# A change to a kernel

A Trainium2 kernel in raw Bass. Each change is traced through the code before it is run; then its result is given, and at the end why.

## The inputs

From the reference program:

~~~python
kernel_name = 'mk_dlrm_tower_d1_rec_r8_f8fbd5'
~~~

The reference program's inputs, by name, type and shape:

~~~text
r_dense_x: float32 [512, 128]
ids: int32 [512, 26]
tbl_0: float32 [1000, 128]
tbl_1: float32 [1250, 128]
tbl_2: float32 [12500, 128]
tbl_3: float32 [125000, 128]
tbl_4: float32 [1250, 128]
tbl_5: float32 [1000, 128]
tbl_6: float32 [1250, 128]
tbl_7: float32 [1250, 128]
tbl_8: float32 [1000, 128]
tbl_9: float32 [12500, 128]
tbl_10: float32 [1250, 128]
tbl_11: float32 [12500, 128]
tbl_12: float32 [1000, 128]
tbl_13: float32 [12500, 128]
tbl_14: float32 [12500, 128]
tbl_15: float32 [1000, 128]
tbl_16: float32 [12500, 128]
tbl_17: float32 [12500, 128]
tbl_18: float32 [12500, 128]
tbl_19: float32 [1000, 128]
tbl_20: float32 [1250, 128]
tbl_21: float32 [1000, 128]
tbl_22: float32 [1250, 128]
tbl_23: float32 [1250, 128]
tbl_24: float32 [1000, 128]
tbl_25: float32 [1250, 128]
W_top1: float32 [479, 512]
b_top1: float32 [512]
W_top2: float32 [512, 256]
b_top2: float32 [256]
W_top3: float32 [256, 1]
~~~

## The kernel

This version passes the check below. Lines that stand in the diff are not repeated here, as marked.

~~~python
# ... lines 1 to 4 stand in the diff
F32R = mybir.dt.float32r
I32 = mybir.dt.int32
ALU = mybir.AluOpType
ACT = mybir.ActivationFunctionType
P = 128
B, D = 512, 128
FIELDS = 26
VECS = FIELDS + 1
QUAD = 32
TILES = B // P
PICKED = [0, 5, 8, 12, 15, 19, 21, 24]
SMALL = 1000
ROWS_EACH = 8
PADDED = P * ROWS_EACH
# ... lines 19 to 59 stand in the diff
            return ctx.enter_context(nc.sbuf_tensor(name, shape, dt))
        def pb(name, shape):
            return ctx.enter_context(nc.psum_tensor(name, shape, F32))
        def sem(name):
            return ctx.enter_context(nc.semaphore(name))
        row_no = sb("row_no", [P, ROWS_EACH])
        neg_row = sb("neg_row", [P, ROWS_EACH])
        ids_i = sb("ids_i", [K, B], I32)
        ids_r = sb("ids_r", [K, B], F32R)
        pick = sb("pick", [K, K, P], F32R)
        off = sb("off", [P, 2, B])
        tbl = sb("tbl", [P, K, ROWS_EACH, D])
        hot = sb("hot", [P, 2, ROWS_EACH, B], F32R)
        part = sb("part", [P, 2, 2, ROWS_EACH, D], F32R)
        ident = sb("ident", [P, P])
        idx = sb("idx", [P, TILES, FIELDS], I32)
# ... lines 76 to 81 stand in the diff
        w3_sb = sb("w3_sb", [P, N2])
        b1_sb = sb("b1_sb", [P, C1])
        b2_sb = sb("b2_sb", [1, N2])
        ones = sb("ones", [1, P])
        h1 = sb("h1", [P, C1, P])
# ... lines 87 to 101 stand in the diff
            return hid[:, c % 2, c // 2, :]
        s_no = sem("row_no_ready")
        s_zero = sem("ident_zeroed")
        s_ident = sem("ident_ready")
        s_ones = sem("ones_ready")
# ... lines 107 to 114 stand in the diff
        s_off = sem("distance_ready")
        s_last = sem("last_one_hots_ready")
        s_hi = sem("high_part_ready")
        s_lo = sem("low_part_ready")
        s_look = sem("looked_up")
        s_found = sem("found_copied")
        s_idx = sem("idx_in")
# ... lines 122 to 127 stand in the diff
        s_pool = sem("pool_passed")
        s_warm = sem("warmed_up")
        s_tr = [sem(f"transposed_in_bank_{i}") for i in range(TP)]
        s_xt = [sem(f"bank_{i}_in_xt") for i in range(TP)]
        s_pad = sem("pad_zeroed")
        s_gram = sem("gram_ready")
        s_main_a = sem("main_rows_copied_act")
        s_main_v = sem("main_rows_copied_dve")
        s_za = sem("z_copied_act")
        s_zv = sem("z_copied_dve")
        s_l1 = sem("layer1_ready")
        s_h1 = sem("h1_ready")
        s_l2 = sem("layer2_ready")
# ... lines 141 to 194 stand in the diff
                sp.dma_start(tbl[:, k], picked_tables[k].rearrange("(p c) d -> p c d", c=ROWS_EACH)
                             ).then_inc(s_tbl[k], 16)
# ... lines 197 to 203 stand in the diff
                sp.dma_start(to[:, :], small).then_inc(s_small, 16)
            sp.wait_ge(s_pad, 1)
            n = 0
            for q, r, rows_each, js in SPARES:
                m = rows_each * js
                sp.dma_start(zt[QUAD * q + r:QUAD * q + r + rows_each, 0:js, :, :].rearrange("i j t b -> i j (t b)"),
                             x_t[n:n + m].rearrange("(i j) b -> i j b", j=js)).then_inc(s_spare, 16)
                n += m
# ... lines 212 to 217 stand in the diff
        @block.gpsimd
        def _(pool):
            pool.memset(ident[:, :], 0.0).then_inc(s_zero, 1)
            pool.wait_ge(s_zero, 1)
            pool.affine_select(out=ident[:, :], in_=ident[:, :], compare_op=ALU.not_equal, fill=1.0,
                               base=0, pattern=[[-1, P]], channel_multiplier=1).then_inc(s_ident, 1)
            pool.iota(row_no[:, :], [[1, ROWS_EACH]], base=0, channel_multiplier=ROWS_EACH,
                      allow_small_or_imprecise_dtypes=True).then_inc(s_no, 1)
            pool.iota(neg_row[:, :], [[-1, ROWS_EACH]], base=0, channel_multiplier=-ROWS_EACH,
                      allow_small_or_imprecise_dtypes=True).then_inc(s_no, 1)
            pool.wait_ge(s_idx, 16)
            for t in range(TILES):
                for k, blk in enumerate(BLOCKS):
# ... lines 231 to 243 stand in the diff
                return act.activation(dst, src, ACT.Copy)
            def high_part(k):
                act.wait_ge(s_tbl[k], 16)
                if k >= 2:
# ... lines 248 to 298 stand in the diff
                for c in chunks:
# ... lines 300 to 317 stand in the diff
        def _(dve):
            dve.memset(ones[:, :], 1.0).then_inc(s_ones, 1)
            dve.memset(zt[:, :, :, :], 0.0).then_inc(s_pad, 1)
            dve.wait_ge(s_ident, 1)
            dve.tensor_copy(pick[:, :, :], ident[0:K, 0:K].rearrange("a (b o) -> a b o", o=1).to_broadcast([K, K, P])
                            ).then_inc(s_pick, 1)
            dve.wait_ge(s_no, 2)
            def low_quarter(k, n):
                here = slice(n * ROWS_EACH // QUARTERS, (n + 1) * ROWS_EACH // QUARTERS)
                dve.wait_ge(s_hi, 2 * k + 1 + n // 2)
# ... lines 328 to 340 stand in the diff
                        n += 1
# ... lines 342 to 382 stand in the diff
                    pe.wait_ge(s_found, k - 1)
                for n in range(2):
                    for c in range(ROWS_EACH):
# ... lines 386 to 392 stand in the diff
                        last = pe.matmul(lookup_bank(k), part[:, i, n, c, :], hot[:, i, c, :],
                                         start=n == 0 and c == 0, stop=n == 1 and c == ROWS_EACH - 1)
                last.then_inc(s_look, 1)
            def transposes(t, k):
                i, n = place(t, k)
                pe.wait_ge(s_rows[t % 2][k], gathers[k] * (t // 2 + 1))
# ... lines 399 to 421 stand in the diff
                    last = pe.matmul(chunk(c), w1_sb[:, j, P * c:P * (c + 1)], zt[:, j, t, :],
                                     start=j == 0 and (t < LAST or c < 2), stop=j == STEPS - 1, skip_group_check=True)
# ... lines 424 to 436 stand in the diff
            last.then_inc(s_warm, 1)
# ... lines 438 to 542 stand in the diff
        for j in range(i + 1, VECS):
            row[i, j] = len(row)
    pairs = len(row)
    out = [[pairs + D] * STEPS for _ in range(P)]
    def pair(a, b):
        return row[min(ORDER[a], ORDER[b]), max(ORDER[a], ORDER[b])]
    for q in range(GROUP):
        for j in range(STEPS):
            v = EARLY_COLS + EARLY * q + j if j < EARLY else LATE_COLS + LATE * q + j - EARLY
            for r in range(v):
# ... lines 553 to 560 stand in the diff
            for j in range(js):
                out[QUAD * q + r][j] = pairs + n
                n += 1
    return out
def kernel(**inputs):
    import numpy as np
    import concourse.bacc as bacc
    from concourse.bass_utils import run_bass_kernel_spmd as run
    nc = bacc.Bacc("TRN2", target_bir_lowering=False, num_devices=1)
    arrays = {}
    def give(name, a):
        arrays[name] = np.ascontiguousarray(a)
# ... lines 573 to 583 stand in the diff
        give("b1", np.asarray(inputs["b_top1"]).reshape(C1, P).T),
        give("w2", inputs["W_top2"]),
        give("b2", np.asarray(inputs["b_top2"]).reshape(1, N2)),
        give("w3", np.asarray(inputs["W_top3"]).reshape(1, N2)),
    ]
    out = nc.dram_tensor("y", (B, 1), F32, kind="ExternalOutput").ap()
    build(nc, *args, out)
    return run(nc, [arrays], core_ids=[0]).results[0]["y"]
~~~

## The check

Each version is built for the chip and then run in the instruction-level simulator with its race detector on. The run must end, and the outputs must be finite and agree with the reference within bounds. A version can fail by a data race, a semaphore race, a deadlock, NaN or inf, wrong values, a read of memory that it has not written, or a refusal by the build. The simulator fills memory that was never written with NaN and refuses most reads of bytes that still belong to an earlier tile.

## Change 1, to the kernel above

~~~diff
--- before.py
+++ after.py
@@ -1,4 +1,5 @@
 from contextlib import ExitStack
+from functools import partial
 import concourse.bass as bass
 from concourse import mybir
 F32 = mybir.dt.float32
@@ -19,41 +20,45 @@
 HALF = ROWS_EACH // 2
 QUARTERS = 4
 K = len(PICKED)
-BY_ACT = [2, 1, 2, 1, 2, 1, 2, 1]
-BY_DVE = [ROWS_EACH - n for n in BY_ACT]
-SQUARES = [sum(BY_ACT[:k]) for k in range(K + 1)]
+BY_ACT = 2
+BY_DVE = ROWS_EACH - BY_ACT
 GATHERED = [f for f in range(FIELDS) if f not in PICKED]
-ORDER = [FIELDS] + PICKED + GATHERED
 AHEAD = K + 1
-DUPS = QUAD - (VECS - 1)
+FRONT = 5
+ORDER = [FIELDS] + PICKED[:FRONT - 1] + GATHERED[:2] + PICKED[FRONT - 1:] + GATHERED[2:]
+PAIR = (FRONT, FRONT + 1)
+DUPS = FRONT
 SLOTS = DUPS + VECS
 COLS = VECS - 1
 GROUP = P // QUAD
-GROUPS = P // GROUP
-PIECE = 4
-PIECES = GROUPS // PIECE
+HALVES = 2
+COUPLES = P // 4
+WIDE = 64
 STEPS, EARLY = 5, 3
 LATE = STEPS - EARLY
 EARLY_COLS = VECS - GROUP * STEPS
 LATE_COLS = EARLY_COLS + GROUP * EARLY
 LOWS = [(3, 1), (2, 1 + EARLY)]
+PAIR_ROW, PAIR_STEP = P - 1, STEPS - 1
 def height(q, early):
     return DUPS + (EARLY_COLS + EARLY * (q + 1) - 1 if early else LATE_COLS + LATE * (q + 1) - 1)
 SPARES = [(0, height(0, True), 17, 3), (1, height(1, True), 14, 3), (2, height(2, True), 11, 3), (3, height(3, True), 1, 2)]
-BLOCKS = [[9, 10], [11, 12, 13, 14], [15, 16, 17, 18], [19, 20, 21, 22], [23, 24, 25, 26]]
+BLOCKS = [[5, 6], [11, 12, 13, 14], [15, 16, 17, 18], [19, 20, 21, 22], [23, 24, 25, 26]]
 NB = len(BLOCKS)
 TP = 2
 FIRST = [("lookup", 0), ("block", 0, 0), ("lookup", 1), ("block", 0, 1), ("lookup", 2), ("block", 0, 2),
-         ("lookup", 3), ("block", 0, 3), ("lookup", 4), ("block", 0, 4), ("lookup", 5), ("lookup", 6),
-         ("block", 1, 0), ("block", 1, 1), ("lookup", 7), ("block", 1, 2), ("block", 1, 3)]
+         ("lookup", 3), ("block", 0, 3), ("lookup", 4), ("block", 0, 4), ("lookup", 5), ("block", 1, 0),
+         ("lookup", 6), ("block", 1, 1), ("lookup", 7), ("block", 1, 2), ("block", 1, 3)]
+BY_ACT_BLOCKS = [(0, k) for k in range(NB)] + [(1, 0), (1, 1)]
 LAST = TILES - 1
 EARLY_BLOCKS = 3
-REST = (LAST + 1) % 2
-EARLY_ROWS = height(GROUP - 1, True)
+def row_of(v):
+    return v - FRONT if v in PAIR else v - AHEAD
 WARM = 10
+WARM_FIRST, WARM_BETWEEN = 6, 6
 N1, N2 = 512, 256
 C1 = N1 // P
-def build(nc, x_t, ids, picked_ids, picked_tables, tables, w1, b1, w2, b2, w3, out):
+def build(nc, x_t, x_p, ids, picked_ids, picked_tables, tables, w1, b1, w2, b2, w3, out):
     ids_v = ids.rearrange("(p t) f -> p t f", t=TILES)
     with ExitStack() as ctx:
         def sb(name, shape, dt=F32):
@@ -76,6 +81,8 @@
         rows = sb("rows", [P, 2, VECS - AHEAD, D])
         found = sb("found", [D, AHEAD, B])
         xt = sb("xt", [D, 2, P, SLOTS])
+        both = sb("both", [P, D])
+        dot = sb("dot", [P, TILES])
         zt = sb("zt", [P, STEPS, TILES, P])
         w1_sb = sb("w1_sb", [P, STEPS, N1])
         w2_sb = sb("w2_sb", [P, C1, N2])
@@ -87,15 +94,18 @@
         h2 = sb("h2", [P, N2])
         y_sb = sb("y_sb", [P, TILES])
         tp = pb("tp", [P, TP, 4, P])
-        gram = pb("gram", [P, 2, GROUPS, QUAD])
+        gram = pb("gram", [P, COUPLES, WIDE])
         hid = pb("hid", [P, 2, 4, P])
-        def gram_bank(i, half):
-            n = GROUPS // 2
-            return gram[:, i, n * half:n * (half + 1), :].rearrange("p g v -> p (g v)")
+        def ids_bank(i):
+            n = COUPLES // 4
+            return gram[:, n * i:n * (i + 1), :].rearrange("p g v -> p (g v)")
         def dve_ids(k):
-            return gram_bank(0, k % 2)
-        act_ids = gram_bank(1, 0)
-        ps2 = hid[:, 0, 2:4, :].rearrange("p a b -> p (a b)")
+            return ids_bank(k % 4)
+        def act_ids(k):
+            return ids_bank(k % 4 if k else 3)
+        def ps2(t):
+            place_of = hid[:, 0, 2:4, :] if t < LAST else tp[:, 0, 0:2, :]
+            return place_of.rearrange("p a b -> p (a b)")
         def lookup_bank(k):
             return hid[:, k % 2, :, :].rearrange("d a b -> d (a b)")
         def chunk(c):
@@ -107,8 +117,10 @@
         s_pick = sem("pick_ready")
         s_picked = sem("picked_ids_in")
         s_ids = sem("picked_ids_converted")
-        s_spread_v = sem("ids_spread_for_dve")
-        s_spread_a = sem("ids_spread_for_act")
+        s_spread = sem("ids_spread")
+        s_first = sem("first_ids_spread_for_act")
+        s_dot = sem("pair_product_ready")
+        s_pair = sem("pair_product_in_z")
         s_spare = sem("dense_rows_in")
         s_tbl = [sem(f"picked_table_in_{k}") for k in range(K)]
         s_hot = sem("one_hot_ready")
@@ -122,6 +134,7 @@
         s_dense = sem("dense_in")
         s_xp = sem("looked_up_in_xt")
         s_rows = [[sem(f"rows_in_{i}_{k}") for k in range(NB)] for i in range(2)]
+        s_end = [sem(f"last_row_in_{i}") for i in range(2)]
         s_w1 = sem("w1_in")
         s_w2 = sem("w2_in")
         s_small = sem("w3_and_biases_in")
@@ -141,54 +154,61 @@
         s_y = sem("y_ready")
         s_out = sem("out_written")
         block = ctx.enter_context(nc.Block())
-        gathers = [16 * len(blk) for blk in BLOCKS]
+        gathers = [16 * (len(blk) - (k == NB - 1)) for k, blk in enumerate(BLOCKS)]
         def place(t, k):
             n = NB * t + k
             return n % TP, n // TP + 1
-        def xt_block(eng, copy, t, k):
-            blk = BLOCKS[k]
+        def xt_block(eng, copy, t, k, part=slice(None)):
+            blk = BLOCKS[k][part]
             i, n = place(t, k)
             eng.wait_ge(s_tr[i], n)
+            at = blk[0] - BLOCKS[k][0]
             copy(xt[:, t % 2, :, DUPS + blk[0]:DUPS + blk[-1] + 1],
-                 tp[:, i, 0:len(blk), :].rearrange("d f b -> d b f")).then_inc(s_xt[i], 1)
-        def mine(s, n, i, g0, g1, v0, v1):
-            return gram[QUAD * s:QUAD * s + n, i, g0:g1, v0:v1].rearrange("p g j -> p j g")
+                 tp[:, i, at:at + len(blk), :].rearrange("d f b -> d b f")).then_inc(s_xt[i], 1)
+        def ahead(eng, copy, t, last):
+            here = found[:, :, P * t:P * (t + 1)]
+            copy(xt[:, t % 2, :, 0:2 * FRONT].rearrange("d b (o k) -> d b o k", o=2),
+                 here[:, 0:FRONT, :].rearrange("d (o k) b -> d b o k", o=1).to_broadcast([D, P, 2, FRONT]))
+            after = DUPS + FRONT + len(PAIR)
+            return copy(xt[:, t % 2, :, after:after + last + 1 - FRONT],
+                        here[:, FRONT:last + 1, :].rearrange("d k b -> d b k"))
+        def mine(s, n, v0, v1):
+            v = COLS * (s % 2)
+            return gram[QUAD * s:QUAD * s + n, :, v + v0:v + v1].rearrange("p g v -> p v g")
         def z_early(copy, t, samples):
             for q in range(GROUP):
                 n, v = height(q, True), EARLY_COLS - 1 + EARLY * q
                 for s in samples:
-                    last = copy(
-                        zt[QUAD * q:QUAD * q + n, 0:EARLY, t, QUAD * s:QUAD * (s + 1)],
-                        mine(s, n, t % 2, 0, GROUPS, v, v + EARLY))
+                    last = copy(zt[QUAD * q:QUAD * q + n, 0:EARLY, t, QUAD * s:QUAD * (s + 1)],
+                                mine(s, n, v, v + EARLY))
             return last
-        def z_late(copy, t, samples, i, g0, g1):
+        def z_late(copy, t, samples):
             for q in range(GROUP):
                 n, v = height(q, False), LATE_COLS - 1 + LATE * q
                 for s in samples:
-                    last = copy(
-                        zt[QUAD * q:QUAD * q + n, EARLY:STEPS, t, QUAD * s + g0:QUAD * s + g1],
-                        mine(s, n, i, g0, g1, v, v + LATE))
+                    last = copy(zt[QUAD * q:QUAD * q + n, EARLY:STEPS, t, QUAD * s:QUAD * (s + 1)],
+                                mine(s, n, v, v + LATE))
             return last
         def z_lows(copy, t, samples):
             for q, v in LOWS:
                 for s in samples:
-                    last = copy(
-                        zt[QUAD * q:QUAD * q + DUPS, 0:EARLY, t, QUAD * s:QUAD * (s + 1)],
-                        mine(s, DUPS, t % 2, 0, GROUPS, v - 1, v - 1 + EARLY))
+                    last = copy(zt[QUAD * q:QUAD * q + DUPS, 0:EARLY, t, QUAD * s:QUAD * (s + 1)],
+                                mine(s, DUPS, v - 1, v - 1 + EARLY))
             return last
-        def z_copies(eng, copy, t, samples, main_done, done, between=None):
+        def z_copies(eng, copy, t, samples, main_done, done, between=(), then=()):
             eng.wait_ge(s_gram, t + 1)
             z_early(copy, t, samples).then_inc(main_done, 1)
-            if between:
-                between()
+            for step in between:
+                step()
             if t < LAST:
-                z_late(copy, t, samples, t % 2, 0, GROUPS)
+                z_late(copy, t, samples)
+            for step in then:
+                step()
             eng.wait_ge(main_done, t + 1)
             z_lows(copy, t, samples).then_inc(done, 1)
         def z_rest(eng, copy, samples, done):
-            for f in range(2):
-                eng.wait_ge(s_gram, TILES + f + 1)
-                z_late(copy, LAST, samples, REST, GROUPS // 2 * f, GROUPS // 2 * (f + 1)).then_inc(done, 1)
+            eng.wait_ge(s_gram, TILES + 1)
+            z_late(copy, LAST, samples).then_inc(done, 1)
         @block.sync
         def _(sp):
             def table_load(k):
@@ -197,7 +217,7 @@
             sp.dma_start(idx[:, :, :], ids_v).then_inc(s_idx, 16)
             for k in range(3):
                 table_load(k)
-            sp.dma_start(found[:, 0, :], x_t).then_inc(s_dense, 16)
+            sp.dma_start(found[:, 0, :], x_p).then_inc(s_dense, 16)
             for k in range(3, K):
                 table_load(k)
             for to, small in ((w3_sb, w3.to_broadcast([P, N2])), (b1_sb, b1), (b2_sb, b2)):
@@ -212,6 +232,13 @@
             for j in range(STEPS):
                 sp.dma_start(w1_sb[:, j, :], w1[:, j, :]).then_inc(s_w1, 16)
             sp.dma_start(w2_sb[:, :, :], w2.rearrange("(c p) n -> p c n", p=P)).then_inc(s_w2, 16)
+            for t in range(TILES):
+                sp.wait_ge(s_dot, t + 1)
+                for h in range(HALVES):
+                    for a in range(2):
+                        n, at = WIDE * h + QUAD * a, WIDE * h + a
+                        sp.dma_start(zt[PAIR_ROW:PAIR_ROW + 1, PAIR_STEP, t, n:n + QUAD],
+                                     dot[at:at + 2 * QUAD - 1:2, t:t + 1]).then_inc(s_pair, 16)
             sp.wait_ge(s_y, TILES)
             sp.dma_start(out.rearrange("(p t) o -> p (t o)", t=TILES), y_sb[:, :]).then_inc(s_out, 16)
             sp.wait_ge(s_out, 16)
@@ -231,13 +258,15 @@
                     if t >= 2:
                         i, n = place(t - 2, k)
                         pool.wait_ge(s_tr[i], n)
+                        if k == 0:
+                            pool.wait_ge(s_dot, t - 1)
                         pool.sem_inc(s_pool, 1)
                     for p in blk:
                         f = ORDER[p]
                         pool.indirect_dma_start(
-                            rows[:, t % 2, p - AHEAD, :], None, tables[f][:, :],
+                            rows[:, t % 2, row_of(p), :], None, tables[f][:, :],
                             bass.IndirectOffsetOnAxis(ap=idx[:, t, f:f + 1], axis=0),
-                        ).then_inc(s_rows[t % 2][k], 16)
+                        ).then_inc(s_end[t % 2] if p == VECS - 1 else s_rows[t % 2][k], 16)
         @block.scalar
         def _(act):
             def copy(dst, src):
@@ -248,51 +277,51 @@
                     act.wait_ge(s_look, k - 1)
                 for half in (slice(0, HALF), slice(HALF, ROWS_EACH)):
                     copy(part[:, k % 2, 0, half], tbl[:, k, half]).then_inc(s_hi, 1)
+            def squares(k):
+                if k:
+                    act.wait_ge(s_spread, k + 1)
+                    act.wait_ge(s_last, k)
+                else:
+                    act.wait_ge(s_first, 1)
+                for n, c in enumerate(range(BY_DVE, ROWS_EACH)):
+                    act.activation(off[:, n, :], act_ids(k), ACT.Square, bias=neg_row[:, c:c + 1]).then_inc(s_off, 1)
             def last_one_hots(k):
-                act.wait_ge(s_spread_a, k + 1)
-                if k >= 1:
-                    act.wait_ge(s_last, k)
                 if k >= 2:
                     act.wait_ge(s_look, k - 1)
-                for n, c in enumerate(range(BY_DVE[k], ROWS_EACH)):
-                    act.activation(off[:, n, :], act_ids, ACT.Square, bias=neg_row[:, c:c + 1]).then_inc(s_off, 1)
-                for n, c in enumerate(range(BY_DVE[k], ROWS_EACH)):
-                    act.wait_ge(s_off, SQUARES[k] + n + 1)
+                for n, c in enumerate(range(BY_DVE, ROWS_EACH)):
+                    act.wait_ge(s_off, BY_ACT * k + n + 1)
                     made = act.activation(hot[:, k % 2, c, :], off[:, n, :], ACT.Relu, bias=1.0, scale=-1.0)
                 made.then_inc(s_last, 1)
-            def ahead(t, first, last):
-                here = found[:, :, P * t:P * (t + 1)].rearrange("d k b -> d b k")
-                if first < DUPS:
-                    copy(xt[:, t % 2, :, first:DUPS], here[:, :, first:DUPS])
-                return copy(xt[:, t % 2, :, DUPS + first:DUPS + last + 1], here[:, :, first:last + 1])
             act.dma_start(ids_i[:, :], picked_ids).then_inc(s_picked, 16)
             act.wait_ge(s_picked, 16)
             copy(ids_r[:, :], ids_i[:, :]).then_inc(s_ids, 1)
             act.wait_ge(s_no, 2)
+            squares(0)
             last_one_hots(0)
             high_part(0)
+            squares(1)
             high_part(1)
             last_one_hots(1)
+            squares(2)
             for step in FIRST:
                 if step[0] == "block":
-                    t, k = step[1:]
-                    if t == 0 or k % 2 == 1:
-                        xt_block(act, copy, t, k)
+                    if step[1:] in BY_ACT_BLOCKS:
+                        xt_block(act, copy, *step[1:])
                     continue
                 k = step[1]
                 act.wait_ge(s_look, k + 1)
                 if k == K - 1:
-                    copy(xt[:, 0, :, DUPS + K], lookup_bank(k)[:, 0:P]).then_inc(s_xp, 1)
+                    copy(xt[:, 0, :, DUPS + len(PAIR) + K], lookup_bank(k)[:, 0:P]).then_inc(s_xp, 1)
                 copy(found[:, k + 1, :], lookup_bank(k)).then_inc(s_found, 1)
                 if k + 2 < K:
                     high_part(k + 2)
                     last_one_hots(k + 2)
+                if k + 3 < K:
+                    squares(k + 3)
                 if k == K - 2:
                     act.wait_ge(s_dense, 16)
                     act.wait_ge(s_found, K - 1)
-                    ahead(0, 0, K - 1)
-            act.wait_ge(s_found, K)
-            ahead(1, 0, K).then_inc(s_xp, 1)
+                    ahead(act, copy, 0, K - 1)
             act.wait_ge(s_small, 48)
             act.wait_ge(s_pad, 1)
             def relus(t, chunks):
@@ -300,18 +329,19 @@
                     act.wait_ge(s_l1, C1 * t + (c + 1))
                     act.activation(h1[:, c, :], chunk(c), ACT.Relu, bias=b1_sb[:, c:c + 1]).then_inc(s_h1, 1)
             z_copies(act, copy, 0, (0, 1), s_main_a, s_za)
-            z_copies(act, copy, 1, (0, 1), s_main_a, s_za, lambda: relus(0, (0, 1)))
-            relus(0, (2, 3))
             xt_block(act, copy, 2, 1)
-            ahead(2, 0, K).then_inc(s_xp, 1)
-            ahead(3, 0, K).then_inc(s_xp, 1)
+            act.wait_ge(s_found, K)
+            ahead(act, copy, 2, K).then_inc(s_xp, 1)
+            z_copies(act, copy, 1, (0, 1), s_main_a, s_za, [partial(relus, 0, (0, 1))], [partial(relus, 0, (2, 3))])
             xt_block(act, copy, 2, 3)
-            relus(1, range(C1))
-            z_copies(act, copy, 2, (0, 1), s_main_a, s_za)
+            relus(1, (0, 1))
+            ahead(act, copy, 3, K).then_inc(s_xp, 1)
+            z_copies(act, copy, 2, (0, 1), s_main_a, s_za, [partial(relus, 1, (2, 3))])
             xt_block(act, copy, 3, 1)
             relus(2, range(C1))
             z_copies(act, copy, LAST, (0, 1), s_main_a, s_za)
             xt_block(act, copy, LAST, 3)
+            xt_block(act, copy, LAST, 4, slice(2, 4))
             z_rest(act, copy, (0, 1), s_za)
             relus(LAST, range(C1))
         @block.vector
@@ -328,13 +358,15 @@
                 dve.tensor_tensor(part[:, k % 2, 1, here], tbl[:, k, here], part[:, k % 2, 0, here],
                                   ALU.subtract).then_inc(s_lo, 1)
             def table(k):
-                dve.wait_ge(s_spread_v, k + 1)
+                dve.wait_ge(s_spread, k + 1)
+                if k:
+                    dve.wait_ge(s_off, BY_ACT * (k + 1))
                 if k >= 2:
                     dve.wait_ge(s_look, k - 1)
                 n = 0
-                for c in range(BY_DVE[k]):
+                for c in range(BY_DVE):
                     made = dve.tensor_scalar(hot[:, k % 2, c, :], dve_ids(k), row_no[:, c:c + 1], None, ALU.is_equal)
-                    if c in (HALF - 1, BY_DVE[k] - 1):
+                    if c in (HALF - 1, BY_DVE - 1):
                         made.then_inc(s_hot, 1)
                     if c >= HALF:
                         low_quarter(k, n)
@@ -342,41 +374,54 @@
                 while n < QUARTERS:
                     low_quarter(k, n)
                     n += 1
-            for k in range(K):
+            def pair_product(t):
+                dve.wait_ge(s_rows[t % 2][0], gathers[0] * (t // 2 + 1))
+                if t:
+                    dve.wait_ge(s_dot, t)
+                dve.scalar_tensor_tensor(both[:, :], rows[:, t % 2, 0, :], 1.0, rows[:, t % 2, 1, :], ALU.mult, ALU.mult,
+                                         accum_out=dot[:, t:t + 1]).then_inc(s_dot, 1)
+            table(0)
+            table(1)
+            pair_product(0)
+            for k in range(2, K):
                 table(k)
             dve.wait_ge(s_small, 48)
             dve.wait_ge(s_pad, 1)
             def results(t):
                 dve.wait_ge(s_l2, t + 1)
-                dve.scalar_tensor_tensor(h2[:, :], ps2, 0.0, w3_sb[:, :], ALU.max, ALU.mult,
+                dve.scalar_tensor_tensor(h2[:, :], ps2(t), 0.0, w3_sb[:, :], ALU.max, ALU.mult,
                                          accum_out=y_sb[:, t:t + 1]).then_inc(s_y, 1)
-            xt_block(dve, dve.tensor_copy, 1, 0)
             xt_block(dve, dve.tensor_copy, 1, 2)
+            xt_block(dve, dve.tensor_copy, 1, 3)
+            dve.wait_ge(s_found, K)
+            ahead(dve, dve.tensor_copy, 1, K).then_inc(s_xp, 1)
             xt_block(dve, dve.tensor_copy, 1, 4)
             z_copies(dve, dve.tensor_copy, 0, (2, 3), s_main_v, s_zv)
             xt_block(dve, dve.tensor_copy, 2, 0)
+            pair_product(1)
+            pair_product(2)
             z_copies(dve, dve.tensor_copy, 1, (2, 3), s_main_v, s_zv)
             xt_block(dve, dve.tensor_copy, 2, 2)
             results(0)
             xt_block(dve, dve.tensor_copy, 2, 4)
-            z_copies(dve, dve.tensor_copy, 2, (2, 3), s_main_v, s_zv, lambda: results(1))
+            z_copies(dve, dve.tensor_copy, 2, (2, 3), s_main_v, s_zv)
             xt_block(dve, dve.tensor_copy, 3, 0)
+            results(1)
+            pair_product(3)
             xt_block(dve, dve.tensor_copy, 3, 2)
+            z_copies(dve, dve.tensor_copy, LAST, (2, 3), s_main_v, s_zv)
             results(2)
-            z_copies(dve, dve.tensor_copy, LAST, (2, 3), s_main_v, s_zv)
-            xt_block(dve, dve.tensor_copy, LAST, 4)
+            xt_block(dve, dve.tensor_copy, LAST, 4, slice(0, 2))
             z_rest(dve, dve.tensor_copy, (2, 3), s_zv)
             results(LAST)
         @block.tensor
         def _(pe):
-            def spread_for_dve(k):
-                if k >= 2:
-                    pe.wait_ge(s_hot, 2 * (k - 1))
-                pe.matmul(dve_ids(k), pick[:, k, :], ids_r[:, :], start=True, stop=True).then_inc(s_spread_v, 1)
-            def spread_for_act(k):
-                if k >= 1:
-                    pe.wait_ge(s_off, SQUARES[k])
-                pe.matmul(act_ids, pick[:, k, :], ids_r[:, :], start=True, stop=True).then_inc(s_spread_a, 1)
+            def spread(k):
+                if k >= 4:
+                    pe.wait_ge(s_hot, 2 * (k - 3))
+                if k == 3:
+                    pe.wait_ge(s_off, BY_ACT)
+                pe.matmul(dve_ids(k), pick[:, k, :], ids_r[:, :], start=True, stop=True).then_inc(s_spread, 1)
             def lookup(k):
                 i = k % 2
                 if k >= 2:
@@ -386,7 +431,7 @@
                         if n == 0 and c in (0, HALF):
                             pe.wait_ge(s_hi, 2 * k + 1 + c // HALF)
                             pe.wait_ge(s_hot, 2 * k + 1 + c // HALF)
-                        if n == 0 and c == BY_DVE[k]:
+                        if n == 0 and c == BY_DVE:
                             pe.wait_ge(s_last, k + 1)
                         if n == 1 and c % (ROWS_EACH // QUARTERS) == 0:
                             pe.wait_ge(s_lo, QUARTERS * k + 1 + c * QUARTERS // ROWS_EACH)
@@ -399,23 +444,25 @@
                 if n > 1:
                     pe.wait_ge(s_xt[i], n - 1)
                 for at, p in enumerate(BLOCKS[k]):
-                    last = pe.transpose(tp[:, i, at, :], rows[:, t % 2, p - AHEAD, :], ident[:, :])
+                    if p == VECS - 1:
+                        pe.wait_ge(s_end[t % 2], 16 * (t // 2 + 1))
+                    last = pe.transpose(tp[:, i, at, :], rows[:, t % 2, row_of(p), :], ident[:, :])
                 last.then_inc(s_tr[i], 1)
             def blocks_in_xt(t, blocks):
                 for k in blocks:
                     i, n = place(t, k)
-                    pe.wait_ge(s_xt[i], n)
+                pe.wait_ge(s_xt[i], n + ((t, k) == (LAST, NB - 1)))
             def z_done(n):
                 pe.wait_ge(s_za, n)
                 pe.wait_ge(s_zv, n)
-            def products(t, i, groups, rows_used, vectors):
-                v0, v1 = vectors
-                for g in groups:
-                    for s in range(GROUP):
-                        b = QUAD * s + g
-                        last = pe.matmul(gram[QUAD * s:QUAD * s + rows_used, i, g, v0 - 1:v1 - 1],
-                                         xt[:, t % 2, b, 0:rows_used], xt[:, t % 2, b, DUPS + v0:DUPS + v1],
-                                         start=True, stop=True, tile_position=(0, QUAD * s))
+            def products(t, couples, v0, v1):
+                for g in couples:
+                    for h in range(HALVES):
+                        b = 2 * (COUPLES * h + g)
+                        last = pe.matmul(
+                            gram[WIDE * h:WIDE * (h + 1), g, 0:2 * COLS].rearrange("p (a v) -> p a v", a=2)[:, :, v0 - 1:v1 - 1],
+                            xt[:, t % 2, b:b + 2, :].rearrange("d a v -> d (a v)"), xt[:, t % 2, b:b + 2, DUPS + v0:DUPS + v1],
+                            start=True, stop=True, tile_position=(0, WIDE * h))
                 return last
             def layer1(t, c, steps):
                 for j in steps:
@@ -424,13 +471,17 @@
                 if steps[-1] == STEPS - 1:
                     last.then_inc(s_l1, 1)
             def bias2(t):
-                pe.wait_ge(s_h1, C1 * t + 3)
-                pe.matmul(ps2, ones[0:1, :], b2_sb[:, :], start=True, stop=False, skip_group_check=True)
+                if t < LAST:
+                    pe.wait_ge(s_h1, C1 * t + 3)
+                pe.matmul(ps2(t), ones[0:1, :], b2_sb[:, :], start=True, stop=False, skip_group_check=True)
             def layer2(t, j):
                 pe.wait_ge(s_h1, C1 * t + j + 1)
-                last = pe.matmul(ps2, h1[:, j, :], w2_sb[:, j, :], start=False, stop=j == C1 - 1, skip_group_check=True)
+                last = pe.matmul(ps2(t), h1[:, j, :], w2_sb[:, j, :], start=False, stop=j == C1 - 1, skip_group_check=True)
                 if j == C1 - 1:
                     last.then_inc(s_l2, 1)
+            def stay_warm(bank, times):
+                for _ in range(times):
+                    pe.matmul(hid[:, bank, 2, :], ident[:, :], ident[:, :], start=True, stop=True, skip_group_check=True)
             pe.wait_ge(s_ident, 1)
             for n in range(WARM):
                 last = pe.matmul(hid[:, 0, n % 4, :], ident[:, :], ident[:, :], start=True, stop=True)
@@ -438,105 +489,95 @@
             pe.wait_ge(s_warm, 1)
             pe.wait_ge(s_pick, 1)
             pe.wait_ge(s_ids, 1)
-            spread_for_dve(0)
-            spread_for_act(0)
-            spread_for_dve(1)
+            spread(0)
+            pe.matmul(act_ids(0), pick[:, 0, :], ids_r[:, :], start=True, stop=True).then_inc(s_first, 1)
+            spread(1)
+            spread(2)
+            stay_warm(1, WARM_FIRST)
             for step in FIRST:
                 if step[0] == "block":
                     transposes(*step[1:])
                     continue
                 k = step[1]
-                if k + 1 < K:
-                    spread_for_act(k + 1)
+                if k + 3 < K:
+                    spread(k + 3)
                 lookup(k)
-                if k + 2 < K:
-                    spread_for_dve(k + 2)
-            def piece(n):
-                return range(PIECE * n, PIECE * (n + 1))
-            def whole(t, n):
-                return products(t, t % 2, piece(n), QUAD, (1, VECS))
             def ready_for_products(t, blocks):
                 blocks_in_xt(t, blocks)
                 pe.wait_ge(s_xp, t + 1)
-            def layer1_all(t, steps):
-                if t >= 1:
+            def ready_for_layer1(t):
+                z_done(t + 1)
+                pe.wait_ge(s_pair, 64 * (t + 1))
+                if t:
                     pe.wait_ge(s_y, t)
-                for c in range(C1):
+            def chunks(t, some):
+                for c in some:
                     if c >= 2:
                         pe.wait_ge(s_h1, C1 * t + c - 1)
-                    layer1(t, c, steps)
+                    layer1(t, c, range(STEPS))
             def layer2_all(t):
                 bias2(t)
                 for j in range(C1):
                     layer2(t, j)
-            every = range(STEPS)
+            whole = (1, VECS)
+            half = COUPLES // 2
             ready_for_products(0, range(NB))
+            pe.wait_ge(s_hot, 2 * K)
+            products(0, range(0, half), *whole)
+            transposes(1, 4)
+            products(0, range(half, COUPLES), *whole).then_inc(s_gram, 1)
+            transposes(2, 0)
             pe.wait_ge(s_found, K - 1)
-            for n in range(PIECES):
-                last = whole(0, n)
-            last.then_inc(s_gram, 1)
-            transposes(1, 4)
+            stay_warm(0, WARM_BETWEEN)
+            transposes(2, 1)
+            z_done(1)
             ready_for_products(1, range(NB))
-            for n in range(PIECES):
-                last = whole(1, n)
-            last.then_inc(s_gram, 1)
-            transposes(2, 0)
-            transposes(2, 1)
+            products(1, range(COUPLES), *whole).then_inc(s_gram, 1)
             pe.wait_ge(s_found, K)
             pe.wait_ge(s_ones, 1)
             pe.wait_ge(s_spare, 16 * len(SPARES))
             pe.wait_ge(s_w1, 16 * STEPS)
             pe.wait_ge(s_w2, 16)
             pe.wait_ge(s_small, 48)
-            z_done(1)
-            layer1_all(0, every)
+            ready_for_layer1(0)
+            chunks(0, range(C1))
             transposes(2, 2)
             layer2_all(0)
             transposes(2, 3)
-            z_done(2)
-            pe.wait_ge(s_y, 1)
-            layer1(1, 0, every)
-            layer1(1, 1, every)
+            ready_for_layer1(1)
+            chunks(1, (0, 1))
             transposes(2, 4)
             ready_for_products(2, range(NB))
-            for n in range(PIECES):
-                last = whole(2, n)
-                if n in (1, 4):
-                    c = 2 + n // 4
-                    pe.wait_ge(s_h1, C1 + c - 1)
-                    layer1(1, c, every)
-            last.then_inc(s_gram, 1)
+            products(2, range(COUPLES), *whole).then_inc(s_gram, 1)
+            chunks(1, (2, 3))
+            transposes(3, 0)
             layer2_all(1)
-            transposes(3, 0)
             transposes(3, 1)
-            z_done(LAST)
-            layer1_all(2, every)
+            ready_for_layer1(2)
+            chunks(2, (0, 1))
             transposes(3, 2)
+            chunks(2, (2, 3))
             ready_for_products(LAST, range(EARLY_BLOCKS))
-            for n in range(PIECES):
-                last = products(LAST, LAST % 2, piece(n), EARLY_ROWS, (1, LATE_COLS))
-                if n == 0:
-                    bias2(2)
-                if n in (1, 2, 3, 4):
-                    layer2(2, n - 1)
-            last.then_inc(s_gram, 1)
+            products(LAST, range(COUPLES), 1, LATE_COLS).then_inc(s_gram, 1)
+            layer2_all(2)
             transposes(LAST, 3)
+            ready_for_layer1(LAST)
+            for c in (0, 1):
+                layer1(LAST, c, range(EARLY))
             transposes(LAST, 4)
-            blocks_in_xt(LAST, range(EARLY_BLOCKS, NB))
-            products(LAST, REST, range(0, GROUPS // 2), QUAD, (LATE_COLS, VECS)).then_inc(s_gram, 1)
-            z_done(TILES)
-            pe.wait_ge(s_y, LAST)
-            layer1(LAST, 0, range(EARLY))
-            products(LAST, REST, range(GROUPS // 2, GROUPS), QUAD, (LATE_COLS, VECS)).then_inc(s_gram, 1)
-            for c in range(1, C1):
+            for c in (2, 3):
                 layer1(LAST, c, range(EARLY))
-            z_done(TILES + 2)
-            layer1(LAST, 0, range(EARLY, STEPS))
-            layer1(LAST, 1, range(EARLY, STEPS))
-            for c in range(2, C1):
-                pe.wait_ge(s_h1, C1 * LAST + c - 1)
+            blocks_in_xt(LAST, (3,))
+            bias2(LAST)
+            blocks_in_xt(LAST, (4,))
+            products(LAST, range(COUPLES), LATE_COLS, VECS).then_inc(s_gram, 1)
+            z_done(TILES + 1)
+            for c in range(C1):
+                if c >= 2:
+                    pe.wait_ge(s_h1, C1 * LAST + c - 1)
                 layer1(LAST, c, range(EARLY, STEPS))
-            layer2_all(LAST)
+            for j in range(C1):
+                layer2(LAST, j)
 def weight_rows():
     row = {}
     for i in range(VECS):
@@ -553,8 +594,9 @@
                 out[QUAD * q + DUPS + r][j] = pair(r, v)
     for q, first in LOWS:
         for j in range(EARLY):
-            for r in range(first + j):
+            for r in range(min(first + j, DUPS)):
                 out[QUAD * q + r][j] = pair(r, first + j)
+    out[PAIR_ROW][PAIR_STEP] = pair(*PAIR)
     n = 0
     for q, r0, rows_each, js in SPARES:
         for r in range(r0, r0 + rows_each):
@@ -573,11 +615,14 @@
         return nc.dram_tensor(name, a.shape, mybir.dt.from_np(arrays[name].dtype), kind="ExternalInput").ap()
     w1 = np.asarray(inputs["W_top1"])
     padded = np.concatenate([w1, np.zeros((1, N1), w1.dtype)])
-    ids, x = np.asarray(inputs["ids"]), np.asarray(inputs["r_dense_x"])
+    couples = np.arange(P).reshape(2, 2, QUAD).transpose(0, 2, 1).reshape(P)
+    x = np.asarray(inputs["r_dense_x"]).reshape(P, TILES, D)
+    ids = np.asarray(inputs["ids"]).reshape(P, TILES, FIELDS)[couples]
     args = [
-        give("x_t", x.reshape(P, TILES, D).transpose(2, 1, 0).reshape(D, B)),
-        give("ids", ids),
-        give("picked_ids", ids.reshape(P, TILES, FIELDS)[:, :, PICKED].transpose(2, 1, 0).reshape(K, B)),
+        give("x_t", x.transpose(2, 1, 0).reshape(D, B)),
+        give("x_p", x[couples].transpose(2, 1, 0).reshape(D, B)),
+        give("ids", ids.reshape(B, FIELDS)),
+        give("picked_ids", ids[:, :, PICKED].transpose(2, 1, 0).reshape(K, B)),
         give("picked_tables", np.stack([np.pad(np.asarray(inputs[f"tbl_{f}"]), ((0, PADDED - SMALL), (0, 0))) for f in PICKED])),
         {f: give(f"tbl_{f}", inputs[f"tbl_{f}"]) for f in GATHERED},
         give("w1", padded[np.array(weight_rows())]),
~~~

### Trace

1. The hunks, in order.
 - Constants: fixed `BY_ACT = 2`; new `FRONT`, `PAIR`, `ORDER`, `DUPS = 5`, `BLOCKS`, `row_of`, warm-up counts.
 - Buffers: new `both` and `dot`; `gram` becomes [P, 32, 64]; `ps2(t)` is in `hid` or, for the last tile, `tp`.
 - Semaphores: `s_spread`, `s_first`, `s_dot`, `s_pair` and `s_end` are new.
 - Copies: `xt_block` takes a part; `ahead`, `mine` and the `z_*` helpers change.
 - SP: four small DMAs per tile move `dot` into `zt`. Pool: `row_of`, `s_end` and a wait on `s_dot`.
 - ACT and DVE: new one-hot split, `pair_product`, new order of blocks.
 - PE: `spread`, paired `products`, a changed `blocks_in_xt`, a new schedule.
 - Host: `couples`, `x_p`, permuted ids, weight rows.

2. PSUM space. `gram` is 32*64*4 = 8192 bytes, four banks; `tp` is 4096, two; `hid` is 4096, two. That is eight banks and fits. One product writes 2*26 = 52 columns of a 64-wide slot, and eight slots fill a bank, so no matmul crosses a bank.

3. Do products land where they are read? SLOTS = 5 + 27 = 32, so the stationary operand has 64 columns and the output covers partitions 64h to 64h+63. The moving operand is [D, 2, 26]. Sample b + a has its block at rows 64h + 32a, columns 26a. `mine` reads partition 32s with offset `COLS * (s % 2)`, which is the same block. `couples` maps position 64h+2g+a to sample 64h+32a+g, matching `zt` column 32s+g. The mapping closes.

4. Slots in `xt`. `ahead` writes 0..9 from `found[0:5]`, then slots from 5+5+2 = 12. Block 0 fills slots 10 and 11. The last looked-up vector goes to 5+2+8 = 15, and block 1 starts at slot 16. All 32 slots have writers. `row_of` gives 0, 1 and 2..17, all inside the 18 rows.

5. Does the pair DMA hit copied rows? EARLY_COLS = 7 and LATE_COLS = 19, so `height(3, False)` = 5+19+7 = 31, partitions 96..126. Row 127 step 4 is written only by the memset and the DMA, and SP waited on `s_pad` earlier. The spare rows start at 14, 17, 20 and 23 and end at 30, 30, 30 and 23. Their count is 51+42+33+2 = 128. The missing pair (5, 6) gets its weight at row 127. This closes.

6. Are the gathered rows of `pair_product` safe from refill? Pool at t = 2, k = 0 waits for `s_tr` and then `pool.wait_ge(s_dot, t - 1)`, value 1, so `pair_product(0)` has finished. At t = 3 it waits for 2. Closed.

7. The `s_pair` count. Each tile adds 4*16 = 64 and PE waits for `64 * (t + 1)`. SP may issue tile 1's DMAs once `s_dot` is 2, without waiting for `s_pair` at 64. The Trainium skill, on why a DMA increments by 16, warns that two DMAs in flight on one semaphore can fill each other's count. This is a possible semaphore race, dependent on how far tile 0's DMAs lag behind tile 1's product, with DVE's z copies of tile 0 between them.

8. Is `s_xp` ambiguous between ACT's `ahead(2)` and DVE's `ahead(1)`? ACT reaches `ahead(2)` after `xt_block(2, 1)`, which needs `s_tr[1]` = 6. PE's `transposes(2, 1)` waits for `s_xt[1]` = 5, given by DVE's block (1, 4) after its `ahead(1)`. The order is fixed.

9. `blocks_in_xt`. The loop is `for k in blocks:` with only `i, n = place(t, k)` in its body. The line `pe.wait_ge(s_xt[i], n + ((t, k) == (LAST, NB - 1)))` is at the level of the `for`, so just the last block is waited for. Do other waits cover the rest?
 - t = 0: block 4 is bank 0, n = 3. ACT copied all five blocks in queue order, so block 4 stands for block 3.
 - t = 1: the last is (1, 4), bank 1, n = 5, by DVE. (1, 2) and (1, 3) are DVE's, earlier in its queue. ACT's (1, 1), bank 0, n = 4, is covered because `transposes(1, 3)` waits for `s_xt[0]` = 4. Closed.
 - t = 3, blocks 0..2: the last is (3, 2), bank 1, n = 9, by DVE. ACT's (3, 1) precedes `relus(2, ...)`, and `chunks(2, (2, 3))` waits for `s_h1` = 9 before the products. Closed.

10. t = 2. The last block is (2, 4): 14, bank 0, n = 8, by DVE. Block (2, 3) is 13, bank 1, n = 7, copied by ACT. Which wait covers `s_xt[1]` = 7 before `products(2, ...)`?
 - `transposes(2, 4)` waits for `s_xt[0]` = 7, which is DVE's (2, 2).
 - `ready_for_layer1(1)` waits for `s_za` = 2, `s_zv` = 2, `s_pair` = 128 and `s_y` = 1. ACT signals `s_za` = 2 at the end of `z_copies(1)`, ahead of `xt_block(act, copy, 2, 3)`.
 - `chunks(1, (0, 1))` has no wait, since c < 2.
 - `s_xp` = 3 is ACT's `ahead(2)`, still before `z_copies(1)`.
 - DVE's path to (2, 4) passes `results(0)`, which waits for `s_l2` = 1. That needs `s_h1` = 4, and `relus(0, (2, 3))` also precedes ACT's block (2, 3).
 - `transposes(3, 0)` does wait for `s_xt[1]` = 7, but it comes after `products(2)`.
 So nothing orders ACT's write of `xt[:, 0, :, 24:28]` (vectors 19..22) before PE reads those slots. The bytes hold tile 0's values, so they are initialised and no NaN arises.

11. Last tile. Block (3, 4) is split, ACT taking 2..3 and DVE 0..1. `place` gives bank 1, n = 10, and the wait is for 11, both increments. `blocks_in_xt(LAST, (3,))` waits for bank 0, n = 10. `bias2(LAST)` then overwrites `tp` bank 0, already read. Closed.

12. Weighing. The unordered read of `xt` at tile 2 is a missing dependence in the program, independent of timing luck for a race detector. The shared `s_pair` count is a second suspicion, less certain to be reported, since its DMAs issue from one queue with long work between. The forecast is a data race between ACT's copy of block (2, 3) and PE's products of tile 2.

Verdict before the run: it fails with a data race (chance of passing: 5 in 100).

### Result

The version failed with a semaphore race.

~~~text
SemaphoreRace: PE (I-1355) waits for semaphore $110 pair_product_in_z >= 64, which can be met by SP (I-77) (incremented it to 16), SP (I-78) (incremented it to 32), SP (I-79) (incremented it to 48), SP (I-80) (incremented it to 64) and also by SP (I-84) (incremented it to 112), SP (I-85) (incremented it to 128), SP (I-87) (incremented it to 144), SP (I-88) (incremented it to 160): on hardware the wait may pass after either.
~~~

## Trying a fix

Step 7 found this: PE's wait for `s_pair` at 64 counts SP's I-77 to I-80, but I-84 to I-88 may fill it. SP must wait for each tile's full count before the next DMAs. Step 10's missing wait, in `blocks_in_xt`, is mended too.

~~~diff
--- before.py
+++ after.py
@@ -235,4 +235,6 @@
             for t in range(TILES):
                 sp.wait_ge(s_dot, t + 1)
+                if t:
+                    sp.wait_ge(s_pair, 64 * t)
                 for h in range(HALVES):
                     for a in range(2):
@@ -452,5 +454,5 @@
                 for k in blocks:
                     i, n = place(t, k)
-                pe.wait_ge(s_xt[i], n + ((t, k) == (LAST, NB - 1)))
+                    pe.wait_ge(s_xt[i], n + ((t, k) == (LAST, NB - 1)))
             def z_done(n):
                 pe.wait_ge(s_za, n)
~~~

Increments 80 to 128 now follow the four that reach 64, and so for each tile. The indented wait makes PE wait for `s_xt[1]` at 7 before `products(2, ...)`. ACT's block (2, 3) needs only PE work issued earlier, so no cycle arises. The split last block still waits for 11. No buffer or count changes; a fault in the rewritten schedule that the first message hid is the remaining risk, a modest one. Chance of passing: 85 in 100.

The patched version failed with a data race.

~~~text
PsumBankConflict: PSUM bank conflict (core 0): Activation READ(tp) and the earlier DVE READ(tp) both use PSUM bank 1, partitions 0-31, and nothing orders them: the earlier instruction is DVE instruction #173 and engine Activation is only synchronized with DVE instructions through #172. Two engines may not access one 2048-byte PSUM bank within the same 32-partition quadrant at the same time, reads included and whether or not their bytes overlap (here partitions 0-127 on DVE and 0-127 on Activation): the bank is one single-ported RAM per partition and the hardware does not arbitrate. On trn2 the NEFF runs to completion and NRT reports TRAINIUM_NC_ERROR_TYPE_PSUM_COLLISION (NRT_EXEC_COMPLETED_WITH_ERR, code 1004), a colliding read can return corrupted data and a colliding Activation or DVE write is mostly dropped; measured for every pairing of a PE write, an Activation read or write and a DVE read or write in one block, clean across quadrants and across banks. Order the two with a semaphore wait, or put them on different banks. (neuron-cc's scheduler fences such pairs, in a pass concour
~~~

### A second try, on top of the first

The `s_pair` fault is gone; another that it hid now shows. DVE instruction #173 and an Activation read both use PSUM bank 1 in `tp`. DVE issues 172 compute instructions up to `results(2)`, so #173 is `xt_block(dve, dve.tensor_copy, LAST, 4, slice(0, 2))`. Change 1 gave ACT `slice(2, 4)` of the same block. Both wait only for `s_tr[1]` at 10, then read one bank on partitions 0 to 127. Step 11 checked their counts but not the bank. A repair can order the two reads or part their banks. Bank 0 is taken by `bias2(LAST)`, so order is simpler: ACT waits for DVE's increment of `s_xt[1]` to 10. Blocks copied whole have one reader each, and PE's wait for `s_xt[i]` before it refills a bank, with the next reader's wait for `s_tr[i]`, orders one block's reader before the next; they need nothing new.

~~~diff
--- before.py
+++ after.py
@@ -344,4 +344,6 @@
             z_copies(act, copy, LAST, (0, 1), s_main_a, s_za)
             xt_block(act, copy, LAST, 3)
+            i, n = place(LAST, 4)
+            act.wait_ge(s_xt[i], n)
             xt_block(act, copy, LAST, 4, slice(2, 4))
             z_rest(act, copy, (0, 1), s_za)
~~~

`s_xt[1]` stands at 9 before the split block, so only DVE's part can bring it to 10; ACT's own increment to 11 follows its wait. DVE's part needs nothing from ACT's, so no deadlock arises, and PE still waits for 11. The remaining reads by both engines in `gram` lie in different quadrants. What is left is a fault in the last steps, such as layer two in `tp`, which looks unlikely. Chance of passing: 87 in 100.

The patched version passed the check.

The pass confirms the `s_pair` and bank-order cures together; the dedented wait's mend was not tested alone, and the patched version was not run on a chip. The split copies can no longer overlap, nor can two tiles' pair DMAs. "SP must wait" is too strong: a semaphore per tile would do. "I-84 to I-88" includes I-86, which is not listed. "The remaining reads by both engines in `gram` lie in different quadrants" fails for the id reads: `act_ids` and `dve_ids` span all partitions. From k = 1 on both read the same bank, and there `dve.wait_ge(s_off, BY_ACT * (k + 1))` orders them.

## Why change 1 failed

The rule for the first fault is in its message, and the Trainium skill's DMA page agrees: with DMAs in flight on one semaphore, later completions can fill an earlier count. DVE does `pair_product(1)` and `pair_product(2)` back to back, and neither depends on PE passing its wait for tile 0's DMAs. Before the change there were no pair DMAs, so no such count existed.

By that page a chip can be harmed: PE could read zeros from the memset in row 127 before the product lands. No wait excludes it. This was not run on a chip.

The rule for the second fault, which the Trainium skill's PSUM page also gives, is that two engines may not access one bank in one quadrant at the same time, reads included, even at disjoint bytes. Before the change DVE alone copied the last block, with `xt_block(dve, dve.tensor_copy, LAST, 4)`.

The trace in hindsight. Step 7 had the first fault: SP "may issue tile 1's DMAs once `s_dot` is 2, without waiting for `s_pair` at 64". It then discounted it as "dependent on how far tile 0's DMAs lag", and step 12 called it "less certain to be reported". That weighed elapsed time, which orders nothing. DVE's z copies of tile 0 do not wait for those DMAs.

Step 10's finding survives a recount: block (2, 3) is number 13, `s_xt[1]` = 7, copied by ACT. The dedented wait asks only for `s_xt[0]` = 8, and neither `s_xp` = 3 nor `s_za` = 2 covers that copy. No message reports it, and the patched version does not have it, since the wait is back inside the loop for every block. Step 12's error was ranking it as the first failure.

Step 11 closed the last tile by counting both increments. It did not ask whether the two halves, read by two engines from one bank of `tp`, were ordered with each other.

To carry over. When a change adds DMAs in a loop on one counting semaphore, and some wait counts only the earlier trips, check that an ordered wait keeps a later trip's DMAs from being issued until the earlier trip's full count has arrived. Time or compute work between trips that does not depend on that count is no such order. When a change splits a copy out of PSUM between two engines, check also that the parts lie in different banks or quadrants, or that a wait orders them.
